# A change to a kernel

A Trainium2 kernel in raw Bass. Each change is traced through the code before it is run; then its result is given, and at the end why.

## The kernel

This version passes the check below. Parts that the changes do not touch are left out, as marked.

~~~python
from contextlib import ExitStack
import concourse.bass as bass
from concourse import mybir
P = 128
NB = 2
NJ = 4
T = NJ * P
TK = 154
KB = 32
TKP = P + KB
KR = TK - P
H = 16
HD = P // H
# ... lines 14 to 32 stand in the diff
U8 = mybir.dt.uint8
# ... lines 34 to 36 left out
AX = mybir.AxisListType
W_FFN = ("wf", "wi", "wc", "uf", "ui", "uc", "wo", "uo")
C_BQ0, C_BF, C_BI, C_BC, C_INC, C_BOF, C_BK1, C_BQ1, C_B1 = 0, 1, 2, 3, 4, 5, 6, 7, 8
N_COLS = C_B1 + E * HC
# ... lines 41 to 58 left out
def two_blocks(nc, x, ctxt, mask, w_ctx, w_l0, w_ffn, w_l1, cols, rows, w1, w2, b2, out):
    with ExitStack() as ctx:
        def sb(name, shape, dt=F32):
            return ctx.enter_context(nc.sbuf_tensor(name, shape, dt))
        bank = [ctx.enter_context(nc.psum_tensor(f"bank{i}", [P, 512], F32)) for i in range(8)]
        def sem(name):
            return ctx.enter_context(nc.semaphore(name))
        x_t = sb("x_t", [P, NB, NJ, P])
# ... lines 67 to 73 stand in the diff
        w3_s = sb("w3_s", [P, 2 * P + E])
        col = sb("col", [P, N_COLS])
# ... lines 76 to 84 left out
        b2_part = sb("b2_part", [3 * E, 3, P], BF16)
# ... lines 86 to 92 stand in the diff
        iota_f = sb("iota_f", [P, E])
# ... lines 94 to 107 left out
        k0 = sb("k0", [P, NB, 2, P])
# ... lines 109 to 126 left out
        NPR = 2 * (HG + 1)
        prob = sb("prob", [P, NPR, T])
        g_act = prob[:, 0:NB * 3].rearrange("p (b g) t -> p b g t", b=NB)
# ... lines 130 to 137 left out
        s_n = a_n
# ... lines 139 to 159 stand in the diff
        o_f = z_f
# ... lines 161 to 188 left out
        ld_ctx = sem("ld_ctx")
        ld_row = sem("ld_row")
        ld_col = sem("ld_col")
# ... lines 192 to 195 left out
        ld_w3 = sem("ld_w3")
# ... lines 197 to 199 left out
        consts_ready = sem("consts_ready")
# ... lines 201 to 203 left out
        r_ready = sem("r_ready")
# ... lines 205 to 211 stand in the diff
        pad_ready = sem("pad_ready")
# ... lines 213 to 216 left out
        rstd_ready = sem("rstd_ready")
# ... lines 218 to 224 stand in the diff
        v0_ready = sem("v0_ready")
        v1_ready = sem("v1_ready")
        kv0_mm = sem("kv0_mm")
# ... lines 228 to 235 stand in the diff
        a_f_ready = sem("a_f_ready")
# ... lines 237 to 257 left out
        s_ready = sem("s_ready")
# ... lines 259 to 273 stand in the diff
        o_ev_ready = sem("o_ev_ready")
# ... lines 275 to 309 left out
        UPB = H + HQ
        UNITS = [(hq, i) for hq in range(HQ) for i in range(HG + 1)]
        UNITS_ALL = NB * UPB
# ... lines 313 to 338 stand in the diff
            return n != NB * E - 1 and (c == 0 or n % 2 == 0 or n < E)
        def lo_counts(n):
            at = [lo_on_pool(v // HC, v % HC) for v in range(n)]
            return sum(at), n - sum(at)
        block = ctx.enter_context(nc.Block())
        @block.sync
        def _(sp):
            for b in range(NB):
                sp.dma_start(x_t[:, b], x[b].rearrange("(p j) d -> p j d", j=NJ)).then_inc(ld_x[b], 16)
            sp.dma_start(row[:], rows.partition_broadcast(P)).then_inc(ld_row, 16)
            sp.dma_start(w0_s[:], w_l0).then_inc(ld_w0, 16)
            sp.dma_start(wf_s[:], w_ffn).then_inc(ld_wf, 16)
            sp.dma_start(w3_s[:], w_l1).then_inc(ld_w3, 16)
            for p in range(3):
# ... lines 353 to 384 stand in the diff
            sp.wait_ge(stored, 16 * len(OUT))
        @block.gpsimd
        def _(pool):
            steps = [0]
            def link(ins):
                steps[0] += 1
                ins.then_inc(pool_step, 1)
                pool.wait_ge(pool_step, steps[0])
# ... lines 393 to 395 left out
            pool.memset(m_half[:], -0.5).then_inc(consts_ready, 1)
            pool.tensor_copy(ident_b[:], ident[:]).then_inc(consts_ready, 1)
            pool.iota(iota_u[:], pattern=[[1, E]], base=0, channel_multiplier=0).then_inc(consts_ready, 1)
            pool.wait_ge(consts_ready, 3)
# ... lines 400 to 407 left out
            def weight_lo(k):
                pool.wait_ge(w_hi, k + 1)
                w, h, lo = (w1_s, w1_h, w1_l) if k < 4 else (w2_s, w2_h, w2_l)
                s = slice(2 * (k % 4), 2 * (k % 4) + 2)
                pool.tensor_tensor(lo[:, s], w[:, s], h[:, s].bitcast(F32), ALU.subtract).then_inc(w_lo, 1)
            def add_rows(dst, src, off, b, done):
                v = row[:, off:off + P].rearrange("p (o d) -> p o d", o=1).broadcast_to([P, NJ, P])
                pool.tensor_tensor(dst[:, b], src[:, b], v, ALU.add).then_inc(done, 1)
            for b in range(NB):
                rstd_of(LN_X, b)
            pool.wait_ge(ld_row, 16)
# ... lines 419 to 429 stand in the diff
                add_rows(y_t, a_n, R_BO0, b, a_bo_ready)
# ... lines 431 to 435 left out
            for b in range(NB):
# ... lines 437 to 440 left out
                for g in range(HG):
                    q = slice(KB * g, KB * g + KB)
                    whole = v1[q, b, 1].rearrange("p (q g d) -> p q g d", g=HG, d=HD)[:, :, g]
                    link(pool.tensor_tensor(v_b[q, b, :, GW * g:GW * g + HD], whole,
# ... lines 445 to 450 stand in the diff
            pool.dma_start(w2_s[:], w2.rearrange("e (c p) d -> p e c d", p=P)).then_inc(ld_w2, 16)
# ... lines 452 to 464 left out
            pool.tensor_tensor(b2_part[:, 2], b2_r[:], b2_part[:, 1], ALU.subtract).then_inc(b2_ready, 1)
# ... lines 466 to 487 left out
        def _(act):
# ... lines 489 to 492 left out
            def copy_out(src, dst, ready, n, done):
                act.wait_ge(ready, n)
                nc.scalar.activation(dst, src, ACT.Copy).then_inc(done, 1)
            def weight_hi(k):
                act.wait_ge(ld_w1 if k < 4 else ld_w2, 16)
                w, h = (w1_s, w1_h) if k < 4 else (w2_s, w2_h)
                s = slice(2 * (k % 4), 2 * (k % 4) + 2)
                nc.scalar.activation(h[:, s], w[:, s], ACT.Copy).then_inc(w_hi, 1)
# ... lines 501 to 504 left out
            def normalise(n, b, src, dst, ready, first=NJ_DVE):
                act.wait_ge(mean_rstd_ready, n * NB + b + 1)
                for j in range(first, NJ):
                    last = nc.scalar.activation(dst[:, b, j], src(b, j), ACT.Identity,
                                                bias=mean_rstd[:, n, b, j:j + 1], scale=rstd[:, n, b, j:j + 1])
# ... lines 510 to 513 left out
            def query_exp(b):
# ... lines 515 to 520 left out
                nc.scalar.activation(q_e[:, b], q_m[:, b], ACT.Exp, scale=-1.0).then_inc(q0_exp, 1)
            def denominator(b):
                act.wait_ge(kv0_ready, b + 1)
                act.wait_ge(q0_ready, b + 1)
                nc.scalar.activation(den[:, b], q0[:, b], ACT.Identity, bias=eps_den[:],
                                     scale=kv0[:, b, P:P + 1]).then_inc(den_ready, 1)
            act.wait_ge(eps_ready, 1)
            nc.scalar.activation(exp_warm[:], eps_den[0:1, :], ACT.Exp)
            for b in range(NB):
# ... lines 530 to 539 stand in the diff
            denominator(0)
# ... lines 541 to 545 left out
            nc.scalar.activation(uo_half[:], wf_s[:, 7 * P:8 * P], ACT.Copy, scale=0.5).then_inc(uo_ready, 1)
            for k in range(4):
# ... lines 548 to 559 stand in the diff
                    if step == 0 and g == 2:
                        copy_out(bank[7][:], z_f[:, 1], z_tr, 2, z_f_ready)
                    act.wait_ge(gates_mm, 3 * step + g + 1)
                    nc.scalar.activation(g_act[:, step, g], bank[3 * step + g][:], ACT.Tanh,
                                         bias=bias[:, g:g + 1], scale=1.0 if g == 2 else 0.5).then_inc(gates_act, 1)
            for b in range(NB):
                act.wait_ge(h_mm, b + 1)
                nc.scalar.activation(h_f[:, b], bank[b][:], ACT.Tanh, bias=col[:, C_BOF:C_BOF + 1],
# ... lines 568 to 582 stand in the diff
                    act.wait_ge(pv_mm, pv_done(u - NPR))
                nc.scalar.activation(prob[:, u % NPR], bank[RING[u % 4]][:], ACT.Exp).then_inc(prob_ready, 1)
            def group_out(m):
                b, hq = divmod(m, HQ)
                act.wait_ge(pv_mm, pv_done(b * UPB + hq * (HG + 1) + HG))
                nc.scalar.activation(o_ev[b][hq], bank[PV[m % 2]][:], ACT.Copy).then_inc(o_ev_ready, 1)
            def tail(b, piece):
# ... lines 590 to 592 left out
                elif piece == T_IN:
                    copy_out(first, e_h[:, b], e_tr, b + 1, e_h_ready)
                    nc.scalar.activation(e_f[:, b], first, ACT.Copy).then_inc(e_f_ready, 1)
# ... lines 596 to 607 left out
            def hidden(n):
                b, e = divmod(n, E)
                for c in range(HC):
# ... lines 611 to 619 left out
                    nc.scalar.activation(hid[:, g % NH], bank[RING[g % 4]][:], ACT.Relu,
                                         bias=col[:, C_B1 + v:C_B1 + v + 1], scale=1.0).then_inc(hid_full, 1)
            def hidden_hi(n):
# ... lines 623 to 636 stand in the diff
                if late == HG and m >= 0:
                    group_out(m)
                if u - UPB in UNIT_ACT:
                    tail(*UNIT_ACT[u - UPB])
# ... lines 641 to 653 left out
            for k, (_, tiles, _) in enumerate(OUT[1:]):
                c = slice(tiles.start * P, tiles.stop * P)
                copy_out(bank[XP[1][0]][:, c], y_f[:, 1, c], y_mm, NB * E, y_f_ready)
        @block.tensor
        def _(pe):
            def transposes(dst, src, done):
# ... lines 660 to 665 stand in the diff
                pe.matmul(bank[b][:, 0:3 * P], ctx_t[:, b, 0:P], wc_s[:, 0:3 * P], start=True, stop=True)\
# ... lines 667 to 671 left out
            pe.wait_ge(consts_ready, 3)
            for b in range(NB):
# ... lines 674 to 689 stand in the diff
            def numerator(b):
# ... lines 691 to 702 left out
            pe.wait_ge(v1_ready, NB)
# ... lines 704 to 713 stand in the diff
            transposes(bank[6], z_n[:, 0], z_tr)
            for step in range(NB):
# ... lines 716 to 736 left out
            for b in range(NB):
                pe.wait_ge(h_act, b + 1)
                for j in range(NJ):
                    last = pe.transpose(bank[6 + b][:, j * P:(j + 1) * P], h_f[:, b, j * P:(j + 1) * P], ident[:])
# ... lines 741 to 799 stand in the diff
                m = b * HQ + hq
                o = bank[PV[m % 2]]
                if i < HG - 1:
                    return
                pe.wait_ge(prob_ready, u + 1)
# ... lines 805 to 813 stand in the diff
                else:
                    last = pe.matmul(o[:], v_b[:, b, hq], prob[:, u % NPR], start=False, stop=True)
                last.then_inc(pv_mm, 1)
            def tail(b, piece):
                first, second = (bank[i] for i in TB)
                if piece <= T_NORM3:
                    hq = piece - T_NORM0
# ... lines 821 to 830 stand in the diff
                        last = pe.transpose(bank[TB[hq % 2]][:, j * P:(j + 1) * P],
                                            o_ev[b][hq][:, j * P:(j + 1) * P], ident[:])
# ... lines 833 to 903 left out
            def y_turn(k):
                b, tiles, to = OUT[k]
                pe.wait_ge(y_f_ready, k + 1)
# ... lines 907 to 919 stand in the diff
                if u == UNITS_ALL + 2:
# ... lines 921 to 946 left out
        def _(dve):
            steps = [0]
            def link(ins):
                steps[0] += 1
                ins.then_inc(dve_step, 1)
                dve.wait_ge(dve_step, steps[0])
            def ln_stats(n, b, src):
# ... lines 954 to 959 left out
                dve.tensor_scalar(vare[:, n, b], mv[:, n, b, :, 1], EPS_LN, None, ALU.add).then_inc(var_ready, 1)
                dve.tensor_scalar(neg_mean[:, n, b], mv[:, n, b, :, 0], -1.0, None, ALU.mult).then_inc(mean_ready, 1)
# ... lines 962 to 969 left out
                return ap.rearrange("p (j d) -> p j d", j=NJ)
# ... lines 971 to 978 stand in the diff
            dve.wait_ge(ld_ctx, 32)
            for g in range(HG):
                last = dve.tensor_copy(ctx_rep[:, :, g], ctx_t[:, :, P:TKP])
# ... lines 982 to 984 left out
            dve.wait_ge(ld_col, 16)
            dve.tensor_scalar(bq0_1[:], col[:, C_BQ0:C_BQ0 + 1], 1.0, None, ALU.add)
            dve.tensor_scalar(bq0_neg[:], col[:, C_BQ0:C_BQ0 + 1], -1.0, None, ALU.mult).then_inc(bq0_ready, 1)
            link(dve.memset(v_b[:], 0.0))
            dve.memset(v_a[:, :, :, HD:HD + 1], 1.0)
            for g in range(HG):
# ... lines 991 to 998 stand in the diff
                dve.tensor_tensor(k0_b[:, b, 0], bank[b][:, 0:P], row[:, R_BK0:R_BK0 + P], ALU.add)
                dve.wait_ge(ctx_b_mm, b + 1)
                link(dve.tensor_tensor(k0_b[:, b, 1], bank[2 + b][:, 0:P], row[:, R_BK0:R_BK0 + P], ALU.add))
                dve.tensor_scalar(k0_m[:, b], k0_b[:, b], 0.0, None, ALU.min).then_inc(k0_neg, 1)
                dve.tensor_tensor(v0[:, b, 0, 0:P], bank[b][:, P:2 * P], row[:, R_BV0:R_BV0 + P], ALU.add)
                dve.tensor_tensor(v0[:, b, 1, 0:P], bank[2 + b][:, P:2 * P], row[:, R_BV0:R_BV0 + P],
                                  ALU.add).then_inc(v0_ready, 1)
            def keys_phi(b):
                dve.wait_ge(k0_exp, b + 1)
                dve.scalar_tensor_tensor(out=k0[:, b], in0=k0_b[:, b], scalar=1.0, in1=k0_e[:, b],
                                         op0=ALU.add, op1=ALU.max).then_inc(k0_ready, 1)
# ... lines 1010 to 1037 left out
            def residual(b):
                dve.wait_ge(att0_mm, b + 1)
                dve.wait_ge(a_bo_ready, b + 1)
                dve.tensor_tensor(y_t[:, b], by_tile(bank[4 + b][:]), y_t[:, b], ALU.add).then_inc(r_ready, 1)
# ... lines 1042 to 1045 left out
            dve.tensor_tensor(gate0[:, 2:3], bank[1][:, 2:3], col[:, C_BC:C_BC + 1], ALU.add)
            dve.tensor_scalar(gate0[:, 0:1], bank[1][:, 0:1], col[:, C_BF:C_BF + 1], 0.5, ALU.add, ALU.mult)
# ... lines 1048 to 1053 stand in the diff
            for j in range(NJ):
# ... lines 1055 to 1073 left out
            for step in range(NB):
# ... lines 1075 to 1083 left out
                dve.scalar_tensor_tensor(out=cell[:, step], in0=g_i[:, step], scalar=0.5 if step == 0 else 1.0,
                                         in1=g_f[:, step], op0=ALU.mult, op1=ALU.add).then_inc(cell_ready, 1)
                dve.wait_ge(cell_ready, step + 1)
            for b in range(NB):
                dve.wait_ge(h_tr, b + 1)
                dve.tensor_tensor(x2[:, b], by_tile(bank[6 + b][:]), x1[:, b], ALU.add).then_inc(x2_ready, 1)
                dve.wait_ge(x2_ready, b + 1)
# ... lines 1091 to 1120 stand in the diff
                    hq = piece - T_NORM0
                    dve.wait_ge(o_turned, b * HQ + hq + 1)
                    view = bank[TB[hq % 2]][:].rearrange("p (n c) -> p n c", c=GW)
                    link(dve.reciprocal(rsum[:, b, hq], view[:, :, HD]))
                    f = slice(hq * HG * HD, (hq + 1) * HG * HD)
                    dve.tensor_tensor(o_t[:, b, :, f].rearrange("p j (g d) -> p j g d", d=HD),
                                      view[:, :, 0:HD].rearrange("p (j g) d -> p j g d", j=NJ),
                                      rsum[:, b, hq].rearrange("p (j g o) -> p j g o", j=NJ, o=1)
                                      .broadcast_to([P, NJ, HG, HD]), ALU.mult).then_inc(o_normed, 1)
                    if piece == T_NORM3:
                        dve.wait_ge(o_normed, (b + 1) * HQ)
# ... lines 1132 to 1178 left out
            def hidden(n):
                for c in range(HC):
# ... lines 1181 to 1184 left out
                    dve.tensor_tensor(h, h, comb_b[:, n % NCB], ALU.mult).then_inc(weighted, 1)
                    if c == 0:
                        dve.wait_ge(weighted, g + 1)
                        dve.tensor_copy(hid_h[:, g % NH], h).then_inc(hid_hi[0], 1)
            def hidden_lo(n):
                for c in range(HC):
                    if not lo_on_pool(n, c):
                        g = n * HC + c
                        dve.wait_ge(hid_hi[c], n + 1)
                        dve.tensor_tensor(hid_l[:, g % NH], hid[:, g % NH], hid_h[:, g % NH].bitcast(F32),
                                          ALU.subtract).then_inc(hid_lo_dve, 1)
            def finish(k):
                b, tiles, to = OUT[k]
                dve.wait_ge(y_tr, k + 1)
# ... lines 1199 to 1211 stand in the diff
            for n in range(NB * E + 1):
# ... lines 1213 to 1222 left out
def kernel(**inputs):
# ... lines 1224 to 1250 left out
    for name, v in laid.items():
        v = np.ascontiguousarray(v)
        arrays[f"in_{name}"] = v
        args.append(nc.dram_tensor(f"in_{name}", v.shape, mybir.dt.from_np(v.dtype), kind="ExternalInput").ap())
    args.append(nc.dram_tensor("out_x", (NB, T, P), F32, kind="ExternalOutput").ap())
# ... lines 1256 to 1258 left out
~~~

## The check

Each version is built for the chip and then run in the instruction-level simulator with its race detector on. The run must end, and the outputs must be finite and agree with the reference within bounds. A version can fail by a data race, a semaphore race, a deadlock, NaN or inf, wrong values, a read of memory that it has not written, or a refusal by the build. The simulator fills memory that was never written with NaN and refuses most reads of bytes that still belong to an earlier tile. The race detector takes semaphore waits and drains, with what follows from them, as order. Queue order serves between TensorE's matmuls and transposes, except in the row-tile case below; on another engine it does not order a compute instruction's write after an earlier compute instruction's read, whatever the distance. It also counts as data races, when nothing orders them, two engines on one PSUM bank and 32-partition quadrant, reads included; two matmuls from different row tiles of one tiling mode into one bank and quadrant; and two Pool instructions in which different Q7 cores both read or both write the same 16 partitions, the cores being counted from each operand's start partition. A wait on an engine's compute instruction covers its earlier compute instructions. Most reads of SBUF or PSUM bytes last written under another tensor's name are refused, padding included.

## Change 1, to the kernel above

~~~diff
--- before.py
+++ after.py
@@ -14,19 +14,18 @@
 HG = 4
 HQ = H // HG
 GW = 32
-HALVES = ((0, 9), (9, 7))
 E = 8
 HC = 2
-BP = 64
 EPS_LN = 1e-5
 EPS_DEN = 1e-6
-MASKED = -3e38
+MASKED = -1.75 * 2.0 ** 127
 QK_SCALE = float(HD) ** -0.5
-SLOTS = ((0, 0), (0, 1), (1, 0), (1, 1), (0, 2), (2, 0))
-ROW_MASK = len(SLOTS) * HD
-ROW_MAX = ROW_MASK + 1
-ROWS_SCORE = ROW_MASK + 1
-ROWS_ALL = ROW_MAX + 3
+QB = HG * HD
+ROW_ONE = 3 * QB
+ROW_MAX = ROW_ONE + HG
+ROWS_SCORE = ROW_ONE + 1
+ROWS_ALL = ROW_MAX + 2 * HG
+NMW = ROWS_ALL - ROW_ONE
 F32 = mybir.dt.float32
 F32R = mybir.dt.float32r
 BF16 = mybir.dt.bfloat16
@@ -67,7 +66,7 @@
         ctx_t = sb("ctx_t", [P, NB, TKP])
         ctx_rep = sb("ctx_rep", [P, NB, HG, KB])
         mask_u = sb("mask_u", [1, NB, TKP], U8)
-        mask_b = sb("mask_b", [1, NB, TKP], BF16)
+        mask_f = sb("mask_f", [1, NB, TKP])
         wc_s = sb("wc_s", [P, 4 * P])
         w0_s = sb("w0_s", [P, 2 * P])
         wf_s = sb("wf_s", [P, 8 * P])
@@ -86,7 +85,9 @@
         pick_e = sb("pick_e", [3 * E, E, P], BF16)
         ident = sb("ident", [P, P])
         ident_b = sb("ident_b", [P, P], BF16)
-        ones_b = sb("ones_b", [3, T], BF16)
+        head_of = sb("head_of", [P, HG])
+        bias_q = sb("bias_q", [ROW_ONE, HQ])
+        bias_k = sb("bias_k", [ROW_ONE, HQ])
         exp_warm = sb("exp_warm", [1, 1])
         m_half = sb("m_half", [P, NJ])
         iota_u = sb("iota_u", [P, E], U32)
@@ -139,21 +140,20 @@
         s_f = a_f
         q1 = q_m
         q_r1 = q_e
-        hid_h = sb("hid_h", [P, NB * 3, T], F32R)
-        hid_l = sb("hid_l", [P, NB * 3, T], F32R)
-        q_part = g_act[:, 0].bitcast(BF16).rearrange("p s (b t) -> p b s t", b=NB)
-        q_stack = sb("q_stack", [P, H, T], BF16)
-        k1 = g_act[:, 0, 1, 0:NB * TKP].rearrange("p (b k) -> p b k", b=NB)
-        k_r1 = g_act[:, 0, 2, 0:NB * TKP].rearrange("p (b k) -> p b k", b=NB)
-        k_part = g_act[:, 1, 1].bitcast(BF16)[:, 0:NB * 3 * TKP].rearrange("p (b s k) -> p b s k", b=NB, s=3)
-        k_stack = sb("k_stack", [P, H, TKP], BF16)
+        hid_hl = sb("hid_hl", [P, 2, NB * 3, T], F32R)
+        hid_h, hid_l = hid_hl[:, 0], hid_hl[:, 1]
+        kz = hid_hl[:].rearrange("p b n t -> p b (n t)")[:, :, 0:H * TKP]\
+            .rearrange("p b (q g k) -> p b q g k", q=HQ, g=HG)
+        q_s = sb("q_s", [P, NB, HQ, T], F32R)
+        k_f = prob[:, NB * 3:NB * 3 + 3].rearrange("p n t -> p (n t)")[:, 0:NB * HQ * TKP]\
+            .rearrange("p (b q k) -> p b q k", b=NB, q=HQ)
+        k_hi = q_s[:, 0].rearrange("p q t -> p (q t)")[:, 0:NB * HQ * TKP]\
+            .rearrange("p (b q k) -> p b q k", b=NB, q=HQ)
         v1 = k0_m
         v_a = sb("v_a", [P, NB, H, GW])
         v_b = sb("v_b", [P, NB, HQ, HG * GW])
-        nmax = sb("nmax", [P, NB, NJ, H])
-        nm_r1 = sb("nm_r1", [P, NB, NJ, H])
-        nm_part = [sb(f"nm_part{k}", [P, NB, NJ, 3, n], BF16) for k, (_, n) in enumerate(HALVES)]
-        nm_f = [sb(f"nm_f{k}", [3 * n, T], BF16) for k, (_, n) in enumerate(HALVES)]
+        nmax = sb("nmax", [P, NB, HQ, NJ * HG])
+        nm_part = sb("nm_part", [P, NB, HQ, NJ, NMW], F32R)
         o_ev = ((q_m[:, 0], q_m[:, 1], q_e[:, 0], q_e[:, 1]), (a_f[:, 0], a_f[:, 1], cell[:, 0], cell[:, 1]))
         rsum = sb("rsum", [P, NB, HQ, NJ * HG])
         o_t = z_n
@@ -205,7 +205,11 @@
         bq0_ready = sem("bq0_ready")
         v_pad = sem("v_pad")
         v_ready = sem("v_ready")
-        k1_ready = sem("k1_ready")
+        kf_ready = sem("kf_ready")
+        kz_ready = sem("kz_ready")
+        k_masked = [sem(f"k_masked{b}") for b in range(NB)]
+        head_ready = sem("head_ready")
+        bias_ready = sem("bias_ready")
         den_ready = sem("den_ready")
         rden_ready = sem("rden_ready")
         b2_ready = sem("b2_ready")
@@ -218,7 +222,7 @@
         mean_rstd_ready = sem("mean_rstd_ready")
         ctx_a_mm = sem("ctx_a_mm")
         ctx_b_mm = sem("ctx_b_mm")
-        k1_mm = sem("k1_mm")
+        k_mm = sem("k_mm")
         k0_neg = sem("k0_neg")
         k0_exp = sem("k0_exp")
         k0_ready = sem("k0_ready")
@@ -228,8 +232,6 @@
         kv0_ready = sem("kv0_ready")
         gate_c_mm = sem("gate_c_mm")
         gate_c_ready = sem("gate_c_ready")
-        k_parts = sem("k_parts")
-        k_stacked = [sem(f"k_stacked{b}") for b in range(NB)]
         a_ready = sem("a_ready")
         a_ready_act = sem("a_ready_act")
         a_tr = sem("a_tr")
@@ -259,15 +261,15 @@
         s_ready_act = sem("s_ready_act")
         s_tr = sem("s_tr")
         s_f_ready = sem("s_f_ready")
-        q1_mm = sem("q1_mm")
-        q_parts = sem("q_parts")
-        q_stacked = [sem(f"q_stacked{b}") for b in range(NB)]
+        q_mm = sem("q_mm")
+        q_hi = sem("q_hi")
+        q_lo = sem("q_lo")
+        q_one = sem("q_one")
         score_mm = sem("score_mm")
         max_taken = sem("max_taken")
         nm_parts = sem("nm_parts")
         nm_tr = sem("nm_tr")
         nm_f_ready = sem("nm_f_ready")
-        nm_stacked = [[sem(f"nm_stacked{b}_{k}") for k in range(2)] for b in range(NB)]
         st_mm = sem("st_mm")
         prob_ready = sem("prob_ready")
         pv_mm = sem("pv_mm")
@@ -313,26 +315,32 @@
         RING = (0, 1, 6, 7)
         PV = (4, 5)
         TB = (2, 3)
+        K_BANK = (0, 2, 3, 7)
         XP = ((4, 5), (2, 3))
         OUT = ((0, slice(0, NJ), XP[0][1]), (1, slice(0, NJ // 2), XP[1][1]), (1, slice(NJ // 2, NJ), XP[0][0]))
-        GROUPS = [(b, k, j, g, min(3, h0 + n - g)) for b in range(NB) for k, (h0, n) in enumerate(HALVES)
-                  for j in range(NJ) for g in range(h0, h0 + n, 3)]
-        END = [[sum(v[:2] <= (b, k) for v in GROUPS) for k in range(2)] for b in range(NB)]
+        GROUPS = [(b, q, t, min(3, NJ * HG - t)) for b in range(NB) for q in range(HQ) for t in range(0, NJ * HG, 3)]
+        GPQ = len(GROUPS) // (NB * HQ)
+        Q_BANK = (6, 7, 4, 5)
         ITEMS = []
-        for n in range(END[0][0], len(GROUPS)):
-            ITEMS.append(n)
-            for b in range(NB):
-                for k in range(2):
-                    if n + 1 == END[b][k] + 3:
-                        ITEMS.append((b, k))
-        ITEMS.append((1, 1))
-        ALONE = 7
-        PER_UNIT = {u: 1 + (u % 2 if u < UPB else 0) for u in range(UNITS_ALL)}
+        for n in range(len(GROUPS)):
+            ITEMS.append(("score", n))
+            if n >= GPQ and n % GPQ == 0:
+                ITEMS.append(("max", n // GPQ - 1))
+            if n // GPQ in (1, 2, 3, 4) and n % GPQ == 3:
+                ITEMS.append(("query", HQ + n // GPQ - 1))
+        ITEMS.append(("max", NB * HQ - 1))
+        ALONE = GPQ + 2
+        PER_HQ = (3, 2, 3, 2, 3)
+        def items_upto(u):
+            return min(len(ITEMS), ALONE + (u + 1) // len(PER_HQ) * sum(PER_HQ) + sum(PER_HQ[:(u + 1) % len(PER_HQ)]))
         def items_after(u):
-            lo = ALONE + sum(PER_UNIT[v] for v in range(u)) if u >= 0 else 0
-            return range(lo, min(len(ITEMS), lo + (PER_UNIT[u] if u >= 0 else ALONE)))
-        def bank_of(n):
-            return RING[n % 4] if n < END[0][0] else TB[ITEMS.index(n) % 2]
+            return range(items_upto(u - 1) if u >= 0 else 0, items_upto(u))
+        for u in range(0, UNITS_ALL, HG + 1):
+            assert ITEMS.index(("max", u // (HG + 1))) < items_upto(u - 1)
+        def item_bank(item):
+            return bank[TB[ITEMS.index(item) % 2]]
+        def query_bank(m):
+            return bank[Q_BANK[m]] if m < HQ else item_bank(("query", m))
         def pv_done(u):
             return u // (HG + 1) * 2 + (2 if u % (HG + 1) == HG else 1)
         def lo_on_pool(n, c):
@@ -353,32 +361,10 @@
                 sp.dma_start(b2_s[p * E:(p + 1) * E], b2).then_inc(ld_b2, 16)
             sp.dma_start(w1_s[:], w1.rearrange("e d h -> d e h")).then_inc(ld_w1, 16)
             sp.wait_ge(mask_ready, 1)
-            for b in range(NB):
-                sp.dma_start(q_stack[BP * b + ROW_MASK:BP * b + ROW_MASK + 1],
-                             ones_b[0:1, :].rearrange("p (o t) -> p o t", o=1).broadcast_to([1, H, T]))\
-                  .then_inc(q_stacked[b], 16)
-                sp.dma_start(k_stack[BP * b + ROW_MAX:BP * b + ROW_MAX + 3],
-                             ones_b[:, 0:TKP].rearrange("p (o t) -> p o t", o=1).broadcast_to([3, H, TKP]))\
-                  .then_inc(k_stacked[b], 16)
-            sp.wait_ge(k_parts, 1)
-            for b in range(NB):
-                for s, (_, kp) in enumerate(SLOTS):
-                    sp.dma_start(k_stack[BP * b + HD * s:BP * b + HD * s + HD], k_part[:, b, kp])\
-                      .then_inc(k_stacked[b], 16)
-                sp.dma_start(k_stack[BP * b + ROW_MASK:BP * b + ROW_MASK + 1],
-                             mask_b[0:1, b:b + 1, :].broadcast_to([1, H, TKP])).then_inc(k_stacked[b], 16)
-            for b in range(NB):
-                for part in range(3):
-                    sp.wait_ge(q_parts, 3 * b + part + 1)
-                    for s, (qp, _) in enumerate(SLOTS):
-                        if qp == part:
-                            sp.dma_start(q_stack[BP * b + HD * s:BP * b + HD * s + HD], q_part[:, b, qp])\
-                              .then_inc(q_stacked[b], 16)
-            for b in range(NB):
-                for k, (h0, n) in enumerate(HALVES):
-                    sp.wait_ge(nm_f_ready, 2 * b + k + 1)
-                    sp.dma_start(q_stack[BP * b + ROW_MAX:BP * b + ROW_MAX + 3, h0:h0 + n], nm_f[k][:])\
-                      .then_inc(nm_stacked[b][k], 16)
+            sp.wait_ge(kz_ready, 1)
+            for b in range(NB):
+                sp.dma_start(kz[ROW_ONE:ROW_ONE + 1, b].rearrange("p q g k -> p (q g) k").bitcast(F32),
+                             mask_f[0:1, b:b + 1, :].broadcast_to([1, H, TKP])).then_inc(k_masked[b], 16)
             for k, (b, tiles, _) in enumerate(OUT):
                 sp.wait_ge(res_ready, k + 1)
                 sp.dma_start(out[b].rearrange("(p j) d -> p j d", j=NJ)[:, tiles], res[:, b, tiles]).then_inc(stored, 16)
@@ -419,11 +405,6 @@
             for b in range(NB):
                 pool.wait_ge(ld_x[b], 16)
                 add_rows(x_beta, x_t, R_BETA, b, x_beta_ready)
-            pool.wait_ge(k1_ready, 1)
-            link(pool.tensor_copy(k_part[:, :, 0], k1[:]))
-            link(pool.tensor_tensor(k_r1[:], k1[:], k_part[:, :, 0], ALU.subtract))
-            link(pool.tensor_copy(k_part[:, :, 1], k_r1[:]))
-            pool.tensor_tensor(k_part[:, :, 2], k_r1[:], k_part[:, :, 1], ALU.subtract).then_inc(k_parts, 1)
             for b in range(NB):
                 pool.wait_ge(a_ready, b + 1)
                 pool.wait_ge(a_ready_act, b + 1)
@@ -445,6 +426,17 @@
                                             bv[q, 1].rearrange("p (q g d) -> p q g d", g=HG, d=HD)[:, :, g],
                                             ALU.add))
             pool.memset(v_done[:], 0.0).then_inc(v_ready, 1)
+            pool.memset(q_s[ROW_ONE:ROW_ONE + 1].bitcast(F32), 1.0).then_inc(q_one, 1)
+            link(pool.memset(k_f[ROW_ONE:ROWS_ALL], 1.0))
+            pool.wait_ge(kf_ready, HQ)
+            link(pool.tensor_copy(k_hi[2 * QB:3 * QB], k_f[2 * QB:3 * QB]))
+            link(pool.tensor_tensor(k_f[2 * QB:3 * QB], k_f[2 * QB:3 * QB], k_hi[2 * QB:3 * QB].bitcast(F32),
+                                    ALU.subtract))
+            pool.wait_ge(head_ready, 1)
+            for g in range(HG):
+                last = pool.tensor_scalar(kz[0:ROWS_ALL, :, :, g], k_f[0:ROWS_ALL], head_of[0:ROWS_ALL, g:g + 1],
+                                          1.0, ALU.mult, ALU.mult)
+            last.then_inc(kz_ready, 1)
             for k in range(0, 4):
                 weight_lo(k)
             pool.wait_ge(w_lo, 4)
@@ -530,10 +522,6 @@
                 normalise(LN_X, b, lambda b, j: x_t[:, b, j], a_n, a_ready_act)
             key_exp(0)
             copy_out(bank[6][:], a_f[:, 0], a_tr, 1, a_f_ready)
-            act.wait_ge(k1_mm, 1)
-            act.wait_ge(ld_col, 16)
-            nc.scalar.activation(k1[:], bank[5][:, 0:NB * TKP].rearrange("p (b k) -> p b k", b=NB), ACT.Identity,
-                                 bias=col[:, C_BK1:C_BK1 + 1], scale=1.0).then_inc(k1_ready, 1)
             query_exp(0)
             key_exp(1)
             copy_out(bank[7][:], a_f[:, 1], a_tr, 2, a_f_ready)
@@ -548,12 +536,16 @@
                 weight_hi(k)
             act.wait_ge(r_ready, 2)
             normalise(LN_R, 1, lambda b, j: y_t[:, b, j], y_t, y_ready, 0)
+            act.wait_ge(bias_ready, 1)
+            for q in range(HQ):
+                act.wait_ge(k_mm, q + 1)
+                src = bank[K_BANK[q]][0:ROW_ONE, 0:NB * TKP].rearrange("p (b k) -> p b k", b=NB)
+                nc.scalar.activation(k_f[0:ROW_ONE, :, q], src, ACT.Identity, bias=bias_k[:, q:q + 1],
+                                     scale=QK_SCALE).then_inc(kf_ready, 1)
             for b in range(NB):
                 normalise(LN_X1, b, lambda b, j: x1[:, b, j], z_n, z_ready_act)
                 if b == 0:
                     copy_out(bank[6][:], z_f[:, 0], z_tr, 1, z_f_ready)
-            for b in range(NB):
-                act.wait_ge(k_stacked[b], 16 * (len(SLOTS) + 2))
             for step in range(NB):
                 bias = gate0 if step == 0 else gate1
                 for g in range(3):
@@ -568,15 +560,18 @@
                                      scale=1.0).then_inc(h_act, 1)
             for b in range(NB):
                 normalise(LN_X2, b, lambda b, j: x2[:, b, j], s_n, s_ready_act)
-                copy_out(bank[2 + b][:], s_f[:, b], s_tr, b + 1, s_f_ready)
-            for k in range(4, 8):
-                weight_hi(k)
-            def max_out(b, k):
-                n = 3 * HALVES[k][1]
-                if b == 1:
-                    act.wait_ge(nm_stacked[0][k], 16)
-                src = bank[TB[ITEMS.index((b, k)) % 2]]
-                copy_out(src[0:n, 0:T // 2].bitcast(BF16), nm_f[k][:], nm_tr, 2 * b + k + 1, nm_f_ready)
+                if b == 0:
+                    copy_out(bank[2][:], s_f[:, 0], s_tr, 1, s_f_ready)
+            def query_hi(m):
+                b, q = divmod(m, HQ)
+                act.wait_ge(q_mm, m + 1)
+                nc.scalar.activation(q_s[0:ROW_ONE, b, q], query_bank(m)[0:ROW_ONE], ACT.Identity,
+                                     bias=bias_q[:, q:q + 1], scale=1.0).then_inc(q_hi, 1)
+            def max_out(m):
+                b, q = divmod(m, HQ)
+                act.wait_ge(nm_tr, m + 1)
+                nc.scalar.activation(q_s[ROW_ONE:ROWS_ALL, b, q], item_bank(("max", m))[ROW_ONE:ROWS_ALL], ACT.Copy)\
+                  .then_inc(nm_f_ready, 1)
             def exps(u):
                 act.wait_ge(st_mm, u + 1)
                 if u >= NPR:
@@ -623,14 +618,23 @@
                 g = n * HC + 1
                 act.wait_ge(weighted, g + 1)
                 nc.scalar.activation(hid_h[:, g % NH], hid[:, g % NH], ACT.Copy).then_inc(hid_hi[1], 1)
-            act.wait_ge(q_stacked[1], 16 * (len(SLOTS) + 1))
+            act.wait_ge(kz_ready, 1)
+            query_hi(0)
+            copy_out(bank[3][:], s_f[:, 1], s_tr, 2, s_f_ready)
+            for m in range(1, HQ):
+                query_hi(m)
             for u in range(-1, UNITS_ALL + LAG + 1):
                 if 0 <= u < UNITS_ALL:
                     exps(u)
                 if u < UNITS_ALL:
                     for i in items_after(u):
-                        if isinstance(ITEMS[i], tuple):
-                            max_out(*ITEMS[i])
+                        kind, m = ITEMS[i]
+                        if kind == "max":
+                            max_out(m)
+                        elif kind == "query":
+                            query_hi(m)
+                if u in (4, 9, 14, 19):
+                    weight_hi(4 + u // 5)
                 if u == UNITS_ALL + 2:
                     hidden(0)
                 m, late = divmod(u - LAG - 1, HG + 1)
@@ -660,6 +664,9 @@
                 for j in range(NJ):
                     last = pe.transpose(dst[:, j * P:(j + 1) * P], src[:, j], ident[:])
                 last.then_inc(done, 1)
+            def three_blocks(w, q):
+                return w.rearrange("p (o d h) -> p o d h", o=1, d=HD)[:, :, :, q * HG:(q + 1) * HG]\
+                    .broadcast_to([P, 3, HD, HG])
             pe.wait_ge(ld_ctx, 32)
             pe.wait_ge(pad_ready, 1)
             for b in range(NB):
@@ -674,16 +681,11 @@
                 pe.wait_ge(a_ready, b + 1)
                 pe.wait_ge(a_ready_act, b + 1)
                 transposes(bank[6 + b], a_n[:, b], a_tr)
-                if b == 0:
-                    pe.matmul(bank[5][:, 0:NB * TKP], wc_s[:, 3 * P:4 * P], ctx_t[:], start=True, stop=True)\
-                      .then_inc(k1_mm, 1)
                 pe.wait_ge(ld_w0, 16)
                 pe.wait_ge(a_f_ready, b + 1)
                 pe.matmul(bank[6 + b][:], w0_s[:, 0:P], a_f[:, b], start=True, stop=True).then_inc(q0_mm, 1)
                 pe.wait_ge(k0_ready, b + 1)
                 pe.wait_ge(v0_ready, b + 1)
-                if b == 1:
-                    pe.wait_ge(k1_ready, 1)
                 o = bank[4 + b][:, 0:P + 1]
                 pe.matmul(o, k0[:, b, 0], v0[:, b, 0], start=True, stop=False)
                 pe.matmul(o, k0[0:KR, b, 1], v0[0:KR, b, 1], start=False, stop=True).then_inc(kv0_mm, 1)
@@ -704,10 +706,16 @@
             pe.wait_ge(ld_wf, 16)
             pe.wait_ge(ld_col, 16)
             for g in range(3):
-                last = pe.matmul(bank[1][:, g:g + 1], wf_s[:, (3 + g) * P:(4 + g) * P], col[:, C_INC:C_INC + 1],
-                                 start=True, stop=True)
+                pe.matmul(bank[1][:, g:g + 1], wf_s[:, (3 + g) * P:(4 + g) * P], col[:, C_INC:C_INC + 1],
+                          start=True, stop=True)
+            for q in range(HQ):
+                last = pe.matmul(bank[1][0:ROW_ONE, 8 + 2 * q:10 + 2 * q], three_blocks(ident[:], q),
+                                 col[:, C_BK1:C_BK1 + 2], start=True, stop=True)
             last.then_inc(gate_c_mm, 1)
             project(1)
+            for q in range(HQ):
+                pe.matmul(bank[K_BANK[q]][0:ROW_ONE, 0:NB * TKP], three_blocks(wc_s[:, 3 * P:4 * P], q), ctx_t[:],
+                          start=True, stop=True).then_inc(k_mm, 1)
             pe.wait_ge(gate_c_ready, 1)
             pe.wait_ge(z_ready, 1)
             pe.wait_ge(z_ready_act, 1)
@@ -741,59 +749,57 @@
                 last.then_inc(h_tr, 1)
             pe.wait_ge(gates_act, 6)
             pe.wait_ge(ld_w3, 16)
-            for b in range(NB):
+            def query(m):
+                b, q = divmod(m, HQ)
+                pe.wait_ge(s_f_ready, b + 1)
+                pe.matmul(query_bank(m)[0:ROW_ONE], three_blocks(w3_s[:, 0:P], q), s_f[:, b], start=True, stop=True)\
+                  .then_inc(q_mm, 1)
+            def turn_in(b):
                 pe.wait_ge(s_ready, b + 1)
                 pe.wait_ge(s_ready_act, b + 1)
                 transposes(bank[2 + b], s_n[:, b], s_tr)
-                pe.wait_ge(s_f_ready, b + 1)
-                pe.matmul(bank[4 + b][:], w3_s[:, 0:P], s_f[:, b], start=True, stop=True).then_inc(q1_mm, 1)
+            turn_in(0)
+            query(0)
+            query(1)
+            turn_in(1)
+            query(2)
+            query(3)
             def scores(n):
-                b, _, j, h0, nh = GROUPS[n]
-                for i in range(nh):
-                    last = pe.matmul(bank[bank_of(n)][:, i * TK:(i + 1) * TK],
-                                     q_stack[BP * b:BP * b + ROWS_SCORE, h0 + i, j * P:(j + 1) * P],
-                                     k_stack[BP * b:BP * b + ROWS_SCORE, h0 + i, 0:TK], start=True, stop=True)
+                b, q, t0, nt = GROUPS[n]
+                o = item_bank(("score", n))
+                if n % GPQ == 0:
+                    pe.wait_ge(q_lo, b * HQ + q + 1)
+                for j in range(t0 // HG, (t0 + nt - 1) // HG + 1):
+                    lo, hi = max(t0, j * HG), min(t0 + nt, (j + 1) * HG)
+                    last = pe.matmul(o[:, (lo - t0) * TK:(hi - t0) * TK].rearrange("p (g k) -> p g k", k=TK),
+                                     q_s[0:ROWS_SCORE, b, q, j * P:(j + 1) * P],
+                                     kz[0:ROWS_SCORE, b, q, lo - j * HG:hi - j * HG, 0:TK], start=True, stop=True)
                 last.then_inc(score_mm, 1)
-            def max_turn(b, k):
-                pe.wait_ge(nm_parts, 2 * b + k + 1)
-                nm_ps = bank[TB[ITEMS.index((b, k)) % 2]][0:3 * HALVES[k][1], 0:T // 2].bitcast(BF16)
+            def max_turn(m):
+                b, q = divmod(m, HQ)
+                pe.wait_ge(nm_parts, m + 1)
                 for j in range(NJ):
-                    last = pe.transpose(nm_ps[:, j * P:(j + 1) * P], nm_part[k][:, b, j], ident_b[:])
+                    last = pe.matmul(item_bank(("max", m))[ROW_ONE:ROWS_ALL, j * P:(j + 1) * P],
+                                     nm_part[:, b, q, j].bitcast(F32), ident[:], start=True, stop=True)
                 last.then_inc(nm_tr, 1)
+            def wait_item(i):
+                kind, m = ITEMS[i]
+                pe.wait_ge({"score": max_taken, "max": nm_f_ready, "query": q_lo}[kind], m + 1)
             def item(i):
                 if i >= 2:
-                    before = ITEMS[i - 2]
-                    if isinstance(before, tuple):
-                        pe.wait_ge(nm_f_ready, 2 * before[0] + before[1] + 1)
-                    else:
-                        pe.wait_ge(max_taken, before + 1)
-                it = ITEMS[i]
-                if isinstance(it, tuple):
-                    max_turn(*it)
-                else:
-                    if it == END[0][1]:
-                        pe.wait_ge(q_stacked[1], 16 * (len(SLOTS) + 1))
-                        pe.wait_ge(k_stacked[1], 16 * (len(SLOTS) + 2))
-                    scores(it)
+                    wait_item(i - 2)
+                kind, m = ITEMS[i]
+                {"score": scores, "max": max_turn, "query": query}[kind](m)
             def st(u):
                 b, n = divmod(u, UPB)
                 hq, i = UNITS[n]
-                pe.wait_ge(nm_stacked[b][0], 16)
-                if hq * HG + (i if i < HG else HG - 1) >= HALVES[1][0]:
-                    pe.wait_ge(nm_stacked[b][1], 16)
-                if u < 4:
-                    pe.wait_ge(max_taken, END[0][0])
-                else:
+                pe.wait_ge(nm_f_ready, b * HQ + hq + 1)
+                if u >= 4:
                     pe.wait_ge(prob_ready, u - 3)
-                o = bank[RING[u % 4]]
-                if i < HG:
-                    last = pe.matmul(o[:], k_stack[BP * b:BP * b + ROWS_ALL, hq * HG + i, 0:P],
-                                     q_stack[BP * b:BP * b + ROWS_ALL, hq * HG + i], start=True, stop=True)
-                else:
-                    for g in range(HG):
-                        last = pe.matmul(o[KB * g:KB * g + KB], k_stack[BP * b:BP * b + ROWS_ALL, hq * HG + g, P:TKP],
-                                         q_stack[BP * b:BP * b + ROWS_ALL, hq * HG + g], start=True, stop=True)
-                last.then_inc(st_mm, 1)
+                elif u >= 2:
+                    pe.wait_ge(q_lo, u - 1)
+                keys = kz[0:ROWS_ALL, b, hq, i, 0:P] if i < HG else kz[0:ROWS_ALL, b, hq, :, P:TKP]
+                pe.matmul(bank[RING[u % 4]][:], keys, q_s[0:ROWS_ALL, b, hq], start=True, stop=True).then_inc(st_mm, 1)
             def pv(u):
                 b, n = divmod(u, UPB)
                 hq, i = UNITS[n]
@@ -805,9 +811,7 @@
                 if i == HG - 1:
                     if m == 0:
                         pe.wait_ge(v_ready, 1)
-                        pe.wait_ge(q_parts, 3 * NB)
-                    if m >= 2:
-                        pe.wait_ge(o_ev_ready, m - 1)
+                    pe.wait_ge(*((o_ev_ready, m - 1) if m >= 2 else (q_lo, 3 + m)))
                     for g in range(HG):
                         last = pe.matmul(o[GW * g:GW * g + GW], v_a[:, b, hq * HG + g], prob[:, (u - i + g) % NPR],
                                          start=True, stop=False)
@@ -821,10 +825,9 @@
                     pe.wait_ge(o_ev_ready, b * HQ + hq + 1)
                     if b == 1 and hq < 3:
                         pe.wait_ge((o_f_ready, gap_ready, comb_f_ready)[hq], 1)
-                    if b == 0 and hq == 0:
-                        pe.wait_ge(max_taken, len(GROUPS))
-                    if b == 0 and hq == 1:
-                        pe.wait_ge(nm_f_ready, 2 * NB)
+                    if b == 0 and hq < 2:
+                        for i in (-2, -1):
+                            wait_item(i)
                     if hq >= 2:
                         pe.wait_ge(o_normed, b * HQ + hq - 1)
                     for j in range(NJ):
@@ -907,13 +910,10 @@
                 for j in range(tiles.start, tiles.stop):
                     last = pe.transpose(bank[to][:, j * P:(j + 1) * P], y_f[:, b, j * P:(j + 1) * P], ident[:])
                 last.then_inc(y_tr, 1)
-            pe.wait_ge(q_stacked[0], 16 * (len(SLOTS) + 1))
-            pe.wait_ge(k_stacked[0], 16 * (len(SLOTS) + 2))
             pe.wait_ge(x2_ready, NB)
-            for n in range(END[0][0]):
-                if n >= 4:
-                    pe.wait_ge(max_taken, n - 3)
-                scores(n)
+            pe.wait_ge(q_one, 1)
+            for b in range(NB):
+                pe.wait_ge(k_masked[b], 16)
             for u in range(-1, UNITS_ALL + LAG):
                 if 0 <= u < UNITS_ALL:
                     st(u)
@@ -971,8 +971,9 @@
             dve.memset(ctx_t[:, :, TK:TKP], 0.0).then_inc(pad_ready, 1)
             dve.memset(eps_den[:], EPS_DEN).then_inc(eps_ready, 1)
             dve.memset(v0[:, :, :, P:P + 1], 1.0)
-            dve.memset(ones_b[:], 1.0)
-            link(dve.memset(mask_b[:], MASKED))
+            link(dve.memset(mask_f[:], MASKED))
+            link(dve.memset(nm_part[:].bitcast(F32), 0.0))
+            dve.memset(nm_part[:, :, :, :, 0:1].bitcast(F32), 1.0)
             link(dve.memset(v_a[:], 0.0))
             dve.wait_ge(ld_x[0], 16)
             ln_stats(LN_X, 0, x_t[:, 0])
@@ -991,8 +992,11 @@
                 last = dve.memset(v_b[KB * g:KB * g + KB, :, :, GW * g + HD:GW * g + HD + 1], 1.0)
             last.then_inc(v_pad, 1)
             dve.wait_ge(ld_mask, 16)
-            dve.tensor_scalar(mask_b[:, :, 0:TK], mask_u[:, :, 0:TK], MASKED, None, ALU.mult)\
+            dve.tensor_scalar(mask_f[:, :, 0:TK], mask_u[:, :, 0:TK], MASKED, None, ALU.mult)\
                .then_inc(mask_ready, 1)
+            dve.wait_ge(consts_ready, 3)
+            dve.tensor_reduce(head_of[:], ident[:].rearrange("p (c g) -> p g c", g=HG), AX.X, ALU.add)\
+               .then_inc(head_ready, 1)
             dve.wait_ge(ld_row, 16)
             def keys_values(b):
                 dve.wait_ge(ctx_a_mm, b + 1)
@@ -1048,6 +1052,9 @@
             dve.tensor_scalar(gate0[:, 1:2], bank[1][:, 1:2], col[:, C_BI:C_BI + 1], 0.5, ALU.add, ALU.mult)
             dve.tensor_scalar(gate1[:, 0:2], col[:, C_BF:C_BF + 2], 0.5, None, ALU.mult)
             dve.tensor_copy(gate1[:, 2:3], col[:, C_BC:C_BC + 1])
+            turned = bank[1][0:ROW_ONE, 8:8 + 2 * HQ].rearrange("p (q c) -> p q c", c=2)
+            dve.tensor_scalar(bias_k[:], turned[:, :, 0], QK_SCALE, None, ALU.mult)
+            dve.tensor_copy(bias_q[:], turned[:, :, 1]).then_inc(bias_ready, 1)
             dve.tensor_scalar(c0_half[:], col[:, C_INC:C_INC + 1], 0.5, None, ALU.mult).then_inc(gate_c_ready, 1)
             residual(1)
             gamma = row[:, R_GAMMA:R_GAMMA + P].rearrange("p (o d) -> p o d", o=1).broadcast_to([P, NJ, P])
@@ -1091,30 +1098,25 @@
                 ln_stats(LN_X2, b, x2[:, b])
             for b in range(NB):
                 ln_apply(LN_X2, b, x2, s_n, NJ_DVE).then_inc(s_ready, 1)
-            for b in range(NB):
-                dve.wait_ge(q1_mm, b + 1)
-                link(dve.tensor_scalar(q1[:, b], bank[4 + b][:], col[:, C_BQ1:C_BQ1 + 1], QK_SCALE, ALU.add,
-                                       ALU.mult))
-                dve.tensor_copy(q_part[:, b, 0], q1[:, b]).then_inc(q_parts, 1)
-                dve.wait_ge(q_parts, 3 * b + 1)
-                link(dve.tensor_tensor(q_r1[:, b], q1[:, b], q_part[:, b, 0], ALU.subtract))
-                dve.tensor_copy(q_part[:, b, 1], q_r1[:, b]).then_inc(q_parts, 1)
-                dve.wait_ge(q_parts, 3 * b + 2)
-                dve.tensor_tensor(q_part[:, b, 2], q_r1[:, b], q_part[:, b, 1], ALU.subtract).then_inc(q_parts, 1)
+            def query_lo(m):
+                b, q = divmod(m, HQ)
+                rows = slice(QB, 2 * QB)
+                dve.wait_ge(q_hi, m + 1)
+                dve.scalar_tensor_tensor(out=q_s[rows, b, q], in0=query_bank(m)[rows], scalar=bias_q[rows, q:q + 1],
+                                         in1=q_s[rows, b, q].bitcast(F32), op0=ALU.add, op1=ALU.subtract)\
+                   .then_inc(q_lo, 1)
             def maximum(n):
-                b, k, j, h0, nh = GROUPS[n]
+                b, q, t0, nt = GROUPS[n]
                 dve.wait_ge(score_mm, n + 1)
-                src = bank[bank_of(n)][:, 0:nh * TK]
-                dve.tensor_reduce(nmax[:, b, j, h0:h0 + nh], src.rearrange("p (h k) -> p h k", k=TK),
+                src = item_bank(("score", n))[:, 0:nt * TK]
+                dve.tensor_reduce(nmax[:, b, q, t0:t0 + nt], src.rearrange("p (h k) -> p h k", k=TK),
                                   AX.X, ALU.max, negate=True).then_inc(max_taken, 1)
-                if n + 1 == END[b][k]:
-                    h0, nh = HALVES[k]
-                    whole, rest, part = nmax[:, b, :, h0:h0 + nh], nm_r1[:, b, :, h0:h0 + nh], nm_part[k][:, b]
+                if n % GPQ == GPQ - 1:
+                    whole = nmax[:, b, q].rearrange("p (j g) -> p j g", g=HG)
+                    hi, lo = (nm_part[:, b, q, :, HG * (1 + k):HG * (2 + k)] for k in range(2))
                     dve.wait_ge(max_taken, n + 1)
-                    link(dve.tensor_copy(part[:, :, 0], whole))
-                    link(dve.tensor_tensor(rest, whole, part[:, :, 0], ALU.subtract))
-                    link(dve.tensor_copy(part[:, :, 1], rest))
-                    dve.tensor_tensor(part[:, :, 2], rest, part[:, :, 1], ALU.subtract).then_inc(nm_parts, 1)
+                    link(dve.tensor_copy(hi, whole))
+                    dve.tensor_tensor(lo, whole, hi.bitcast(F32), ALU.subtract).then_inc(nm_parts, 1)
             def tail(b, piece):
                 first, second = (bank[i] for i in TB)
                 if piece <= T_NORM3:
@@ -1199,13 +1201,18 @@
                 dve.tensor_tensor(res[:, b, tiles], by_tile(bank[to][:])[:, tiles], x3[:, b, tiles], ALU.add)\
                    .then_inc(res_ready, 1)
             dve.tensor_copy(iota_f[:], iota_u[:])
-            for n in range(END[0][0]):
-                maximum(n)
+            query_lo(0)
             for u in range(-1, UNITS_ALL + LAG):
                 if u < UNITS_ALL:
                     for i in items_after(u):
-                        if not isinstance(ITEMS[i], tuple):
-                            maximum(ITEMS[i])
+                        kind, m = ITEMS[i]
+                        if kind == "score":
+                            maximum(m)
+                            if m == GPQ - 1:
+                                for k in range(1, HQ):
+                                    query_lo(k)
+                        elif kind == "query":
+                            query_lo(m)
                 if u - UPB in UNIT_DVE:
                     tail(*UNIT_DVE[u - UPB])
             tail(1, T_NORM3)
~~~

### Trace

1. Hunks in order.
- Constants: QB=32, ROW_ONE=96, ROW_MAX=100, ROWS_SCORE=97, ROWS_ALL=108, NMW=12, new MASKED.
- Buffers: `mask_f`, `head_of`, `bias_q`, `bias_k`, `hid_hl` (holding `kz`), `q_s` (holding `k_hi`), `k_f` in `prob` slots 6..8, `nm_part`; the stacks go.
- Semaphores: kf/kz/k_masked/head/bias/k_mm/q_* replace the stacking ones.
- Schedule: K_BANK, Q_BANK, GROUPS, ITEMS, `items_upto`.
- SP: mask rows only.
- Pool: the k1 split leaves; `kz` is built.
- ACT: key copy, `query_hi`, `max_out`; `weight_hi(4..7)` moves into the unit loop.
- PE: `three_blocks`, bias and key matmuls, `query`, `scores`, `max_turn`, `st`, `pv` and tail waits.
- DVE: memsets, `head_of`, biases, `query_lo`, `maximum`.

2. Space. q_stack (16 KiB) and k_stack (5 KiB) go; q_s is 2·4·512·4 = 16 KiB. nm_part adds 1536 B and mask_f 1280 B; hid_hl equals hid_h plus hid_l. The total falls.

3. Is the row layout right? The old copy moved 128 partitions to [8,16], so partition = d·16+h. `three_blocks` views columns as (d h) and takes four heads, giving row 32s+4d+g, so p%4=g. `head_of` sums ident columns congruent to g: one exactly where p%4==g. Rows 100+g and 104+g obey this too. Row 96 receives the mask for every g through `kz[ROW_ONE:ROW_ONE + 1, b]`. Rows 97..99 of `kz` may hold 1, but `nm_part` columns 1..3 are zero, so `max_out` puts zero in q_s there. The algebra agrees.

4. Precision blocks. q is hi, lo, hi; k is hi, hi, lo. `query_lo` forms (psum+bias)−hi on rows 32..63, all operands starting at 32. Pool subtracts k_hi on rows 64..95. Products are hh+lh+hl. The scale is on k and on bias_k, once. C_BK1=6 and C_BQ1=7 are adjacent, matching `turned[:, :, 0]` and `[:, :, 1]`.

5. Could MASKED overflow? 1.75·2^127 is finite with few mantissa bits, so its hi is itself and lo is 0. A fully masked row has nmax=+1.75·2^127, and the sum cancels. The identity matmul multiplies finite values by zero, so no NaN arises.

6. Do the aliases collide? k_f fills 1280 of 1536 words in prob slots 6..8, clear of g_act (0..5). `exps(6)` is the first overwrite, after ACT's `act.wait_ge(kz_ready, 1)`. The same wait covers k_hi before `query_hi(0)`. kz needs 2560 of 3072 words per b. hid_h is rewritten only after `hidden(0)` at u=42; its PE matmuls follow every `st`, and the semaphore chain carries that.

7. Pool cores. The q_s and k_f memsets both start at 96 (core 0). The k_f one is linked, as are the two row-64 instructions. The `kz` writes start at 0, on the same cores as `weight_lo`. The last v_b write was linked too. No unlinked mismatch appears in printed lines.

8. Early PSUM. Key matmuls use banks 0,2,3,7 after `project(1)` and `v1_ready`. ACT empties them before `normalise(LN_X1...)`, and PE waits `z_ready_act` before bank 6 and the gates, so bank 7 and bank 0 reuse are behind it. Bank 1 columns 8..15 are read by DVE before `gate_c_ready`. The removed ACT `ld_col` wait is replaced transitively: `bias_ready` follows DVE's `dve.wait_ge(ld_col, 16)`.

9. Items. 48 scores + 8 maxima + 4 queries = 60; GPQ=6, ALONE=8. Indices: scores 0..6 at 0..6, max 0 at 7, query 4 at 11, max 1 at 15, max 2 at 23, max 7 at 59. `items_upto(-1)`=8, (4)=21, (9)=34, (19)=60. The assertion holds: 7<8, 15<21, 23<34, 59<60.

10. First trips. Items 0..7 use banks 2,3 alternately. PE item 2 waits max_taken 1. Score 6 waits q_lo 2; DVE runs `query_lo(1..3)` after maximum 5, before maximum 6, so no cycle. Max 0 waits nm_parts 1, set after maximum 5. Middle: query 4 in bank 3 waits for item 9; its successor on that bank waits q_lo 5, which follows ACT's q_hi. Last: max 7 at u=19, and the tail calls `wait_item` for -2 and -1.

11. Score boundaries. Group t0=3: the first matmul covers j=0, g=3 in columns 0..153; the second j=1, g=0..1 in 154..461. That fits one bank, and every matmul overwrites. `nmax` index t=4j+g matches the `(j g)` view.

12. Unit banks. u=0,1 use banks 0,1, emptied at `h_act`. u=2 waits q_lo 1 (bank 6), u=3 waits q_lo 2 (bank 7). pv m=0 waits q_lo 3 (bank 4), m=1 q_lo 4 (bank 5). Both row sets of q_s for `st` follow `nm_f_ready`. `max_out` rewrites row 96 after the scores of that (b,q), through score_mm, nm_parts and nm_tr.

13. `max_turn` output rows 96..107 stay in the last quadrant with M=12. Contraction counts 97, 108 and 128 all need the full array height, so no row-tile pairing is added.

14. Does s_f survive? s_f is a_f, also o_ev[1]. Query 7 reads s_f[:, 1] around u=10; batch 1's group_out is past u=20, after PE's pv semaphore. Safe.

15. Could Pool and ACT lock? Pool waits `kf_ready` 4; ACT reaches it after `normalise(LN_R, 1)`, which needs an rstd. Where Pool calls `rstd_of(LN_R, ...)` lies in omitted lines: before the new block it is fine, after it would be a cycle. No printed line shows the cycle. `weight_hi(4..7)` at u=4,9,14,19 feeds Pool before batch 0's tail; its Pool consumer is also omitted.

16. The mask DMA: SP waits mask_ready and kz_ready, then writes [1,16,160] with equal dtypes through the bitcast; PE waits each k_masked 16, so the data has landed by the DMA rule of the Trainium skill's "DMA: Bandwidth & Descriptors".

17. Weighing. No printed line yields an illegal operand. The riskiest new access is k_f inside `prob`, closed by ACT's `act.wait_ge(kz_ready, 1)` ahead of the exps. The residual doubt is a deadlock from Pool's position at `pool.wait_ge(kf_ready, HQ)`. The forecast is a pass.

Verdict before the run: it passes the check (chance of passing: 72 in 100).

### Result

The version was refused by the build.

~~~text
AssertionError: matmul: the stationary operand (lhsT) lowers to [[128, 128], [0, 3], [16, 8], [1, 4]], which must be a [K, M] pattern with exactly one free dimension (got 4 dims including the partition dim); slice or rearrange lhsT so its free dims merge (the compiler back end: "RHS AP can only have one free dimension")
  line 1263, in kernel: two_blocks(nc, *args)
  line 661, in two_blocks: @block.tensor
  line 712, in _: last = pe.matmul(bank[1][0:ROW_ONE, 8 + 2 * q:10 + 2 * q], three_blocks(ident[:], q),
~~~

## Why change 1 failed

Another version passed the same check. Against the failing version (the hunks that bear on the fault; 2 others are left out):

~~~diff
--- before.py
+++ after.py
@@ -144,7 +144,12 @@
         hid_h, hid_l = hid_hl[:, 0], hid_hl[:, 1]
         kz = hid_hl[:].rearrange("p b n t -> p b (n t)")[:, :, 0:H * TKP]\
             .rearrange("p b (q g k) -> p b q g k", q=HQ, g=HG)
+        kz_t = hid_hl[:].rearrange("p b n t -> p b (n t)")[:, :, H * TKP:H * TKP + HQ * P]\
+            .rearrange("p b (q g k) -> p b q g k", q=HQ, g=HG)
         q_s = sb("q_s", [P, NB, HQ, T], F32R)
+        wq_r = sb("wq_r", [P, HQ, 3, QB])
+        wk_r = sb("wk_r", [P, HQ, 3, QB])
+        ident_r = sb("ident_r", [P, HQ, 3, QB])
         k_f = prob[:, NB * 3:NB * 3 + 3].rearrange("p n t -> p (n t)")[:, 0:NB * HQ * TKP]\
             .rearrange("p (b q k) -> p b q k", b=NB, q=HQ)
         k_hi = q_s[:, 0].rearrange("p q t -> p (q t)")[:, 0:NB * HQ * TKP]\
@@ -209,6 +214,7 @@
         kz_ready = sem("kz_ready")
         k_masked = [sem(f"k_masked{b}") for b in range(NB)]
         head_ready = sem("head_ready")
+        blocks_ready = sem("blocks_ready")
         bias_ready = sem("bias_ready")
         den_ready = sem("den_ready")
         rden_ready = sem("rden_ready")
@@ -361,10 +367,11 @@
                 sp.dma_start(b2_s[p * E:(p + 1) * E], b2).then_inc(ld_b2, 16)
             sp.dma_start(w1_s[:], w1.rearrange("e d h -> d e h")).then_inc(ld_w1, 16)
             sp.wait_ge(mask_ready, 1)
-            sp.wait_ge(kz_ready, 1)
-            for b in range(NB):
-                sp.dma_start(kz[ROW_ONE:ROW_ONE + 1, b].rearrange("p q g k -> p (q g) k").bitcast(F32),
-                             mask_f[0:1, b:b + 1, :].broadcast_to([1, H, TKP])).then_inc(k_masked[b], 16)
+            sp.wait_ge(kz_ready, 2 * HG)
+            for b in range(NB):
+                for dst, k0 in ((kz, 0), (kz_t, P)):
+                    sp.dma_start(dst[ROW_ONE:ROW_ONE + 1, b].rearrange("p q g k -> p (q g) k").bitcast(F32),
+                                 mask_f[0:1, b:b + 1, k0:TKP].broadcast_to([1, H, TKP - k0])).then_inc(k_masked[b], 16)
             for k, (b, tiles, _) in enumerate(OUT):
                 sp.wait_ge(res_ready, k + 1)
                 sp.dma_start(out[b].rearrange("(p j) d -> p j d", j=NJ)[:, tiles], res[:, b, tiles]).then_inc(stored, 16)
@@ -405,6 +412,15 @@
             for b in range(NB):
                 pool.wait_ge(ld_x[b], 16)
                 add_rows(x_beta, x_t, R_BETA, b, x_beta_ready)
+            def three_blocks(dst, w):
+                for k in range(3):
+                    pool.tensor_copy(dst[:, :, k].rearrange("p q (d g) -> p q d g", g=HG),
+                                     w.rearrange("p (d q g) -> p q d g", q=HQ, g=HG)).then_inc(blocks_ready, 1)
+            three_blocks(ident_r, ident[:])
+            pool.wait_ge(ld_ctx, 32)
+            three_blocks(wk_r, wc_s[:, 3 * P:4 * P])
+            pool.wait_ge(ld_w3, 16)
+            three_blocks(wq_r, w3_s[:, 0:P])
             for b in range(NB):
                 pool.wait_ge(a_ready, b + 1)
                 pool.wait_ge(a_ready_act, b + 1)
@@ -434,9 +450,10 @@
                                     ALU.subtract))
             pool.wait_ge(head_ready, 1)
             for g in range(HG):
-                last = pool.tensor_scalar(kz[0:ROWS_ALL, :, :, g], k_f[0:ROWS_ALL], head_of[0:ROWS_ALL, g:g + 1],
-                                          1.0, ALU.mult, ALU.mult)
-            last.then_inc(kz_ready, 1)
+                pool.tensor_scalar(kz[0:ROWS_ALL, :, :, g], k_f[0:ROWS_ALL], head_of[0:ROWS_ALL, g:g + 1],
+                                   1.0, ALU.mult, ALU.mult).then_inc(kz_ready, 1)
+                pool.tensor_scalar(kz_t[0:ROWS_ALL, :, :, g], k_f[0:ROWS_ALL, :, :, P:TKP],
+                                   head_of[0:ROWS_ALL, g:g + 1], 1.0, ALU.mult, ALU.mult).then_inc(kz_ready, 1)
             for k in range(0, 4):
                 weight_lo(k)
             pool.wait_ge(w_lo, 4)
@@ -664,9 +681,6 @@
                 for j in range(NJ):
                     last = pe.transpose(dst[:, j * P:(j + 1) * P], src[:, j], ident[:])
                 last.then_inc(done, 1)
-            def three_blocks(w, q):
-                return w.rearrange("p (o d h) -> p o d h", o=1, d=HD)[:, :, :, q * HG:(q + 1) * HG]\
-                    .broadcast_to([P, 3, HD, HG])
             pe.wait_ge(ld_ctx, 32)
             pe.wait_ge(pad_ready, 1)
             for b in range(NB):
@@ -708,15 +722,18 @@
             for g in range(3):
                 pe.matmul(bank[1][:, g:g + 1], wf_s[:, (3 + g) * P:(4 + g) * P], col[:, C_INC:C_INC + 1],
                           start=True, stop=True)
+            pe.wait_ge(blocks_ready, 9)
             for q in range(HQ):
-                last = pe.matmul(bank[1][0:ROW_ONE, 8 + 2 * q:10 + 2 * q], three_blocks(ident[:], q),
+                last = pe.matmul(bank[1][0:ROW_ONE, 8 + 2 * q:10 + 2 * q], ident_r[:, q].rearrange("p k c -> p (k c)"),
                                  col[:, C_BK1:C_BK1 + 2], start=True, stop=True)
             last.then_inc(gate_c_mm, 1)
             project(1)
             for q in range(HQ):
-                pe.matmul(bank[K_BANK[q]][0:ROW_ONE, 0:NB * TKP], three_blocks(wc_s[:, 3 * P:4 * P], q), ctx_t[:],
+                pe.matmul(bank[K_BANK[q]][0:ROW_ONE, 0:NB * TKP], wk_r[:, q].rearrange("p k c -> p (k c)"),
+                          ctx_t[:],
                           start=True, stop=True).then_inc(k_mm, 1)
             pe.wait_ge(gate_c_ready, 1)
+            pe.wait_ge(kf_ready, HQ)
             pe.wait_ge(z_ready, 1)
             pe.wait_ge(z_ready_act, 1)
             transposes(bank[6], z_n[:, 0], z_tr)
@@ -752,7 +769,8 @@
             def query(m):
                 b, q = divmod(m, HQ)
                 pe.wait_ge(s_f_ready, b + 1)
-                pe.matmul(query_bank(m)[0:ROW_ONE], three_blocks(w3_s[:, 0:P], q), s_f[:, b], start=True, stop=True)\
+                pe.matmul(query_bank(m)[0:ROW_ONE], wq_r[:, q].rearrange("p k c -> p (k c)"), s_f[:, b],
+                          start=True, stop=True)\
                   .then_inc(q_mm, 1)
             def turn_in(b):
                 pe.wait_ge(s_ready, b + 1)
@@ -798,7 +818,7 @@
                     pe.wait_ge(prob_ready, u - 3)
                 elif u >= 2:
                     pe.wait_ge(q_lo, u - 1)
-                keys = kz[0:ROWS_ALL, b, hq, i, 0:P] if i < HG else kz[0:ROWS_ALL, b, hq, :, P:TKP]
+                keys = kz[0:ROWS_ALL, b, hq, i, 0:P] if i < HG else kz_t[0:ROWS_ALL, b, hq].rearrange("p g k -> p (g k)")
                 pe.matmul(bank[RING[u % 4]][:], keys, q_s[0:ROWS_ALL, b, hq], start=True, stop=True).then_inc(st_mm, 1)
             def pv(u):
                 b, n = divmod(u, UPB)
@@ -913,7 +933,7 @@
             pe.wait_ge(x2_ready, NB)
             pe.wait_ge(q_one, 1)
             for b in range(NB):
-                pe.wait_ge(k_masked[b], 16)
+                pe.wait_ge(k_masked[b], 32)
             for u in range(-1, UNITS_ALL + LAG):
                 if 0 <= u < UNITS_ALL:
                     st(u)
~~~

The message names the bias matmul: `three_blocks(ident[:], q)` is the stationary operand. The helper splits the 128 columns as (d h), adds an `o` dimension broadcast to 3, and slices four of sixteen heads. It therefore lowers to `[0, 3], [16, 8], [1, 4]`. These do not merge: four heads end after 4 elements while d steps 16, and the block step is 0. The rule, stated by the message, is that lhsT has one free dimension.

The key matmul on `wc_s` and `query` on `w3_s` pass the same form. A further form stands in `st`: `kz[0:ROWS_ALL, b, hq, :, P:TKP]` has free dimensions `[160, 4], [1, 32]`, which cannot merge either. By the same rule it is very likely refused once reached (not run).

The repair cures both. Pool copies build `ident_r`, `wk_r` and `wq_r` contiguously, counted by `blocks_ready`, and PE waits for 9. `kz_t` stores the four 32-key tails adjacently, so `(g k)` merges to 128; its own mask DMAs raise `k_masked` to 32.

The old kernel passed because each stationary operand it printed was a plain slice, such as `wc_s[:, 3 * P:4 * P]` or `k_stack[..., P:TKP]` with a single head index.

On a chip. The build refuses this version, so no program exists and nothing reaches a chip.

The trace in hindsight. Step 3 took `three_blocks` as a column layout and traced its algebra ("row 32s+4d+g"), but never lowered it to steps and counts as the lhsT of a matmul. Step 13 checked only contraction rows and output partitions, and step 17 then claimed that no printed line gives an illegal operand. The `rearrange`, the slice `q * HG:(q + 1) * HG` and `.broadcast_to([P, 3, HD, HG])` print steps 0, 16 and 1, which no single free dimension can hold.

No step examined the `keys` expression in `st`, where tails of 32 keys sit 160 apart. Step 11 checked the column bounds of the score output, not the shape of any stationary operand.

The doubt in step 15, a cycle at `pool.wait_ge(kf_ready, HQ)`, did not materialise: the passing version keeps that wait and ends its run. The arithmetic of steps 9 and 10 recounts correctly.

To carry over. When a change feeds a matmul's stationary operand through a rearrange, a broadcast or a slice of an inner dimension, write out its [step, count] pairs and check that all free dimensions merge into one.
